# A change to a kernel

A Trainium2 kernel in raw Bass. Each change is traced through the code before it is run; then its result is given, and at the end why.

## The inputs

The reference program's inputs, by name, type and shape:

~~~text
x: float32 [64, 128, 128]
adj: float32 [64, 128, 128]
L0_gnn_w_se: float32 [3, 128]
L0_gnn_b_se: float32 [3]
L0_gnn_conv1_w: float32 [128, 128, 1]
L0_gnn_bn1_g: float32 [128]
L0_gnn_bn1_b: float32 [128]
L0_gnn_bn1_m: float32 [128]
L0_gnn_bn1_v: float32 [128]
L0_gnn_conv2_w: float32 [128, 128, 17]
L0_gnn_bn2_g: float32 [128]
L0_gnn_bn2_b: float32 [128]
L0_gnn_bn2_m: float32 [128]
L0_gnn_bn2_v: float32 [128]
L0_gnn_w_msg: float32 [128, 128]
L0_gnn_b_msg: float32 [128]
L0_gnn_w_ih: float32 [384, 256]
L0_gnn_b_ih: float32 [384]
L0_gnn_w_hh: float32 [384, 128]
L0_gnn_b_hh: float32 [384]
L1_gnn_weight: float32 [128, 128]
L1_gnn_bias: float32 [128]
~~~

## The kernel

This version passes the check below. Parts that the changes do not touch are left out, as marked.

~~~python
import concourse.bass as bass
from concourse import mybir
from contextlib import ExitStack
F32 = mybir.dt.float32
F32R = mybir.dt.float32r
ALU = mybir.AluOpType
ACT = mybir.ActivationFunctionType
AX = mybir.AxisListType
B, N, D = 64, 128, 128
GG = 4
W = GG * N
NG = B // GG
CG = 2 * GG
NS = NG // 2
TAPS = 17
PH = 4
QN = N // PH
QP = QN + 4
EPS = 1e-5
S = 3
MS = D + S
MP = MS + 1
SR = 4 * (S + 1)
XRING, ARING = 8, 6
V_G1, V_B1, V_M1, V_V1, V_G2, V_B2, V_M2, V_V2, V_IR, V_IZ, V_IN, V_HR, V_HZ, V_HN = range(14)
V_MASK = 14
NV = V_MASK + GG
A0, A1, A2, A3, T16, M22, M12, M32, M21, M23 = 0, 4, 8, 12, 16, 17, 21, 25, 29, 33
NW = 37
X12, X21, X32, X23, X11, X31, X13, X33, X22 = range(9)
def gnn_kernel(nc, x_in, adj_in, vec_in, early_in, conv_in, gate_in, late_in, bias_in, out):
    ctx = ExitStack()
    with ctx:
        def sb(name, shape, dt=F32):
            return ctx.enter_context(nc.sbuf_tensor(name, shape, dt))
        def pb(name, width=512):
            return ctx.enter_context(nc.psum_tensor(name, [128, width], F32))
        def sem(name):
            return ctx.enter_context(nc.semaphore(name))
# ... lines 40 to 57 left out
        w_l1, l1_bias = late[:, 0:D], late[:, D:2 * D].unsqueeze(1).to_broadcast([128, GG, D])
# ... lines 59 to 100 left out
        def piece(i):
            return work[:, i * W:(i + 1) * W]
# ... lines 103 to 105 left out
        x1 = [piece(6), piece(7)]
        h2 = [piece(8), piece(9)]
# ... lines 108 to 110 left out
        rs2 = [sb(f"rs2{i}", [128, GG]) for i in range(2)]
        nb2 = [sb(f"nb2{i}", [128, GG]) for i in range(2)]
        pF, pH, pP, pQ = pb("pF"), pb("pH"), pb("pP"), pb("pQ")
        pNR = pb("pNR", 1024)
        pN, pR = pNR[:, 0:W], pNR[:, W:2 * W]
        pZ, pI = pb("pZ"), pb("pI")
# ... lines 117 to 119 left out
        stored = [sem(f"stored{i}") for i in range(XRING)]
# ... lines 121 to 129 left out
        st1_set, mv1_set, ve1_set, rs1_set, nb1_set, hn_set = map(
            sem, ("st1_set", "mv1_set", "ve1_set", "rs1_set", "nb1_set", "hn_set"))
        hT_placed, hhi_set, hT_set, hlo_set = map(sem, ("hT_placed", "hhi_set", "hT_set", "hlo_set"))
        conv1_done, c1_set, pre_set, cxhi_set, cxlo_set = map(
            sem, ("conv1_done", "c1_set", "pre_set", "cxhi_set", "cxlo_set"))
        ms_done, s_set, sq_set, sv_set, svhi_set, svlo_set, pair_set, turned, left_set, right_set = map(
            sem, ("ms_done", "s_set", "sq_set", "sv_set", "svhi_set", "svlo_set", "pair_set", "turned",
                  "left_set", "right_set"))
        dist_done, exp_set, att_set, msg_set, nmp_done, nhi_set, nlo_set = map(
            sem, ("dist_done", "exp_set", "att_set", "msg_set", "nmp_done", "nhi_set", "nlo_set"))
        f_done = [sem(f"f{i}_done") for i in range(1, 6)]
        s1_set, s32_set, t_set, sumE_set, sumO_set, sum_half = map(
            sem, ("s1_set", "s32_set", "t_set", "sumE_set", "sumO_set", "sum_half"))
        ct_set, xchi_set, xclo_set = map(sem, ("ct_set", "xchi_set", "xclo_set"))
        hidden_done, r_done, z_done, i_done = map(sem, ("hidden_done", "r_done", "z_done", "i_done"))
        ghn_set, tr_set, tz_set, rh_set, v_set, nn_set, zh_set, zn_set, oT_set = map(
            sem, ("ghn_set", "tr_set", "tz_set", "rh_set", "v_set", "nn_set", "zh_set", "zn_set", "oT_set"))
        o_placed, x1_set, st2_set, mv2_set, ve2_set, rs2_set, nb2_set, h2_set, x1b_set = map(
            sem, ("o_placed", "x1_set", "st2_set", "mv2_set", "ve2_set", "rs2_set", "nb2_set", "h2_set", "x1b_set"))
        uT_done, uT_set, l1_done, out_set = map(sem, ("uT_done", "uT_set", "l1_done", "out_set"))
        def have(eng, s, n):
            if n > 0:
                eng.wait_ge(s, n)
        def xs(g, j=None):
            t = x_ring[:, g % XRING]
            return t if j is None else t[:, j * N:(j + 1) * N]
        def adjs(g, j=None):
            t = adj_ring[:, g % ARING]
            return t if j is None else t[:, j * N:(j + 1) * N]
        def half(pair_of, g):
            return pair_of[(g // 2) % 2][:, (g % 2) * W:(g % 2 + 1) * W]
        def graph(t, j):
            return t[:, j * N:(j + 1) * N]
        def turn_bank(g):
            return pI if g == 1 else pF
        def conv1_bank(g):
            return pQ if g == 1 else pH
        def rows_bank(g):
            return (pZ, pI)[g] if g < 2 else pF
        def dist_bank(g):
            return rows_bank(g) if g < 2 else (pH if g % 2 else pF)
        def z_bank(g):
            return pQ if g % 2 else pZ
        def taps(n, first=0):
            return slice(first * D, (first + n) * D)
        W_PARTS = (taps(5, T16), taps(8, M12), taps(8, M21), taps(8, A0), taps(8, A2))
        W_SUMS = (2, 2, 3, 0, 0)
        CX_PARTS = ((X22, X22 + 1), (X12, X21 + 1), (X32, X23 + 1), (X11, X31 + 1), (X13, X33 + 1))
        CX_PRES = (0, 1, 2, 4, 5)
        CX_FILLS = (0, 1, 2, 4, 4)
        def cx_source(k):
            return c1[:, 3:4] if k == 0 else px[:, CX_PARTS[k][0]:CX_PARTS[k][1]]
        block = ctx.enter_context(nc.Block())
        @block.sync
        def _(sp):
            def load_x(g):
                sp.dma_start(xs(g), x_in[:, g * W:(g + 1) * W]).then_inc(x_loaded[g % XRING], 16)
            def load_adj(g):
                sp.dma_start(adjs(g), adj_in[:, g * W:(g + 1) * W]).then_inc(adj_loaded[g % ARING], 16)
            load_x(0)
            sp.dma_start(early[:], early_in).then_inc(early_loaded, 16)
            load_x(1)
            sp.dma_start(conv[:, 0:TAPS * D], conv_in).then_inc(conv_loaded, 16)
            sp.dma_start(bias_raw, bias_in).then_inc(bias_loaded, 16)
            load_x(2)
            load_x(3)
            load_adj(0)
            load_adj(1)
            sp.dma_start(gate, gate_in).then_inc(gate_loaded, 16)
            load_adj(2)
            load_adj(3)
            load_x(4)
            for g in range(4, ARING):
                load_adj(g)
            sp.wait_ge(gate_split, 1)
            for g in range(5, XRING):
                load_x(g)
            for g in range(NG):
                if g + ARING < NG:
                    sp.wait_ge(uT_done, g + 1)
                    load_adj(g + ARING)
                sp.wait_ge(out_set, g + 1)
                sp.dma_start(out[:, g * W:(g + 1) * W], xs(g)).then_inc(stored[g % XRING], 16)
                if g + XRING < NG:
                    sp.wait_ge(stored[g % XRING], 16 * (g // XRING + 1))
                    load_x(g + XRING)
            for i in range(XRING):
                sp.wait_ge(stored[i], 16 * len(range(i, NG, XRING)))
        @block.tensor
        def _(pe):
            def split_product(acc, w_hi, w_lo, m_hi, m_lo, start, stop):
                pe.matmul(acc, w_hi, m_hi, start=start, stop=False)
                pe.matmul(acc, w_hi, m_lo, start=False, stop=False)
                return pe.matmul(acc, w_lo, m_hi, start=False, stop=stop)
            def product(acc, side, x, weights):
                for j, w in enumerate(weights):
                    last = split_product(acc[:, side * CG * QN:(side + 1) * CG * QN],
                                         conv_hi[:, w * D:(w + 1) * D], conv_lo[:, w * D:(w + 1) * D],
                                         cx_hi[:, x, :, j:j + QN], cx_lo[:, x, :, j:j + QN],
                                         start=j == 0, stop=j == len(weights) - 1)
                return last
            def four(first, more=False):
                return list(range(first, first + 4)) + ([T16] if more else [])
            def gate_part(acc, part, which, m_hi, m_lo, start, stop):
                w = slice((3 * part + which) * D, (3 * part + which + 1) * D)
                return split_product(acc, gate_hi[:, w], gate_lo[:, w], m_hi, m_lo, start, stop)
            def keep_clock(n):
                for _ in range(n):
                    pe.matmul(pP[:, 0:N], ident[:], ident[:], start=True, stop=True)
            def x_turn(g):
                have(pe, hn_set, g + 1)
                if g % 2 == 0:
                    have(pe, nlo_set, g if g > 2 else 0)
                    have(pe, hlo_set, 1 if g == 2 else 0)
                elif g > 1:
                    have(pe, hlo_set, g)
                for j in range(GG):
                    last = pe.transpose(graph(turn_bank(g), j), graph(hn[g % 2], j), ident[:])
                last.then_inc(hT_placed, 1)
            def conv1(g):
                if g == 0:
                    pe.wait_ge(early_split, 1)
                have(pe, hlo_set, g + 1)
                if g % 2 == 0:
                    have(pe, x1_set, g - 3)
                if g > 1:
                    have(pe, c1_set, g)
                split_product(conv1_bank(g)[:], early_hi[:], early_lo[:], half(h_hi, g), half(h_lo, g), True, True)\
                    .then_inc(conv1_done, 1)
            def messages(g):
# ... lines 260 to 281 left out
            def distances(g):
# ... lines 283 to 286 left out
                pe.matmul(dist_bank(g)[:], left[:], right[:].rearrange("r g n -> r (g n)"),
                          start=True, stop=True).then_inc(dist_done, 1)
            def neighbour_sums(g):
                have(pe, att_set, g + 1)
# ... lines 291 to 298 left out
                last.then_inc(nmp_done, 1)
            def gates_h(g):
                if g == 0:
                    pe.wait_ge(gate_split, 1)
                if g % 2 == 0:
                    have(pe, msg_set, min(g + 4, NG))
                    have(pe, out_set, g - 1)
                else:
                    have(pe, ghn_set, g)
                gate_part(pN, 2, 2, half(h_hi, g), half(h_lo, g), True, True).then_inc(hidden_done, 1)
                if g % 2:
                    have(pe, tr_set, g)
                gate_part(pR, 2, 0, half(h_hi, g), half(h_lo, g), True, False)
                if g == 0:
                    have(pe, nlo_set, 2)
                gate_part(z_bank(g)[:], 2, 1, half(h_hi, g), half(h_lo, g), True, False)
            def gates_n(g):
                have(pe, nlo_set, g + 1)
                gate_part(pR, 1, 0, half(n_hi, g), half(n_lo, g), False, False)
                gate_part(z_bank(g)[:], 1, 1, half(n_hi, g), half(n_lo, g), False, False)
                if g % 2:
                    have(pe, v_set, g)
                else:
                    have(pe, out_set, g)
                gate_part(pI[:], 1, 2, half(n_hi, g), half(n_lo, g), True, False)
            def gates_c(g):
                have(pe, xclo_set, g + 2 - g % 2)
                j = slice(g % 2 * GG, (g % 2 + 1) * GG)
                m_hi = xc_hi[:, :, j].rearrange("p k g m -> p g k m")
                m_lo = xc_lo[:, :, j].rearrange("p k g m -> p g k m")
                gate_part(pR, 0, 0, m_hi, m_lo, False, True).then_inc(r_done, 1)
                gate_part(pI[:], 0, 2, m_hi, m_lo, False, True).then_inc(i_done, 1)
                gate_part(z_bank(g)[:], 0, 1, m_hi, m_lo, False, True).then_inc(z_done, 1)
            def back_bank(g):
                return pI if g % 2 else pZ
            def o_turn(g):
                have(pe, oT_set, g + 1)
                if g % 2 == 0:
                    have(pe, exp_set, min(g + 4, NG))
                else:
                    have(pe, v_set, g + 1)
                bank = pI if g % 2 else pH
                for j in range(GG):
                    last = pe.transpose(graph(bank, j), graph(zh[g % 2], j), ident[:])
                last.then_inc(o_placed, 1)
            def adj_h2(g):
                have(pe, h2_set, g + 1)
                have(pe, tz_set, g + 1)
                for j in range(GG):
                    last = pe.matmul(graph(back_bank(g), j), graph(h2[g % 2], j), adjs(g, j), start=True, stop=True)
                last.then_inc(uT_done, 1)
            def layer2(g):
                if g == 0:
                    pe.wait_ge(late_loaded, 16)
                have(pe, uT_set, g + 1)
                for j in range(GG):
                    last = pe.matmul(graph(back_bank(g), j), graph(h2[g % 2], j), w_l1, start=True, stop=True)
                last.then_inc(l1_done, 1)
            def opening():
                pe.wait_ge(ident_set, 1)
                keep_clock(17)
                x_turn(0)
                x_turn(1)
                keep_clock(9)
                conv1(0)
                conv1(1)
                messages(0)
                pe.wait_ge(w_split, 1)
                pe.wait_ge(cxlo_set, 1)
                product(pP, 0, X22, four(M22, True))
                messages(1)
                rows_turn(0)
                pe.wait_ge(w_split, 2)
                pe.wait_ge(cxlo_set, 2)
                product(pP, 1, X12, four(M12, True)).then_inc(f_done[0], 1)
                distances(0)
                rows_turn(1)
                pe.wait_ge(w_split, 3)
                product(pQ, 0, X21, four(M21, True))
                x_turn(2)
                distances(1)
                neighbour_sums(0)
                pe.wait_ge(cxlo_set, 3)
                product(pQ, 1, X23, four(M23)).then_inc(f_done[1], 1)
                conv1(2)
                messages(2)
                x_turn(3)
                neighbour_sums(1)
                pe.wait_ge(s1_set, 1)
                product(pP, 0, X32, four(M32)).then_inc(f_done[2], 1)
                conv1(3)
                messages(3)
                pe.wait_ge(w_split, 5)
                pe.wait_ge(cxlo_set, 5)
                pe.wait_ge(t_set, 1)
                product(pQ, 0, X11, four(A0, True))
                rows_turn(2)
                product(pQ, 1, X13, four(A2)).then_inc(f_done[3], 1)
                distances(2)
                pe.wait_ge(s32_set, 1)
                rows_turn(3)
                product(pP, 0, X31, four(A1))
                distances(3)
                neighbour_sums(2)
                product(pP, 1, X33, four(A3)).then_inc(f_done[4], 1)
                neighbour_sums(3)
                for g in range(2):
                    gates_h(g)
                    gates_n(g)
                    gates_c(g)
            def step(t):
                a, b, p, q, pp, qq = 2 * t + 2, 2 * t + 3, 2 * t, 2 * t + 1, 2 * t - 2, 2 * t - 1
                front, middle = t + 1 < NS, t < NS
                if front:
                    x_turn(a)
                o_turn(pp)
                if middle:
                    have(pe, cxlo_set, 5 * t + 1)
                    have(pe, ct_set, 2 * t)
                    product(pP, 0, X22, four(M22, True))
                if front:
                    conv1(a)
                    messages(a)
                    x_turn(b)
                if middle:
                    have(pe, cxlo_set, 5 * t + 2)
                    product(pP, 1, X12, four(M12, True)).then_inc(f_done[0], 1)
                o_turn(qq)
                if front:
                    conv1(b)
                    messages(b)
                    rows_turn(a)
                if middle:
                    have(pe, tz_set, 2 * t)
                    product(pQ, 0, X21, four(M21, True))
                if front:
                    distances(a)
                adj_h2(pp)
                if middle:
                    have(pe, cxlo_set, 5 * t + 3)
                    product(pQ, 1, X23, four(M23)).then_inc(f_done[1], 1)
                if front:
                    rows_turn(b)
                layer2(pp)
                if middle:
                    have(pe, s1_set, t + 1)
                    product(pP, 0, X32, four(M32)).then_inc(f_done[2], 1)
                adj_h2(qq)
                if front:
                    distances(b)
                    neighbour_sums(a)
                if middle:
                    have(pe, cxlo_set, 5 * t + 5)
                    have(pe, t_set, t + 1)
                    product(pQ, 0, X11, four(A0, True))
                layer2(qq)
                if middle:
                    product(pQ, 1, X13, four(A2)).then_inc(f_done[3], 1)
                if front:
                    neighbour_sums(b)
                if middle:
                    have(pe, s32_set, t + 1)
                    product(pP, 0, X31, four(A1))
                    product(pP, 1, X33, four(A3)).then_inc(f_done[4], 1)
                    for g in (p, q):
                        gates_h(g)
                        gates_n(g)
                        gates_c(g)
            opening()
            for t in range(1, NS + 1):
                step(t)
        @block.scalar
        def _(act):
            def split_hi(t, k):
                have(act, c1_set if k == 0 else pre_set, 2 * t + 2 if k == 0 else 5 * t + CX_PRES[k])
                have(act, f_done[CX_FILLS[k]], t)
                act.activation(cx_hi[:, CX_PARTS[k][0]:CX_PARTS[k][1]], cx_source(k), ACT.Copy).then_inc(cxhi_set, 1)
            def round_w(k):
                have(act, wsum_set, W_SUMS[k])
                act.activation(conv_hi[:, W_PARTS[k]], conv[:, W_PARTS[k]], ACT.Copy).then_inc(w_rounded, 1)
            def first(g):
                have(act, nb1_set, g // 2)
                have(act, hT_placed, g - 1)
                for j in range(GG):
                    i = (g % 2) * GG + j
                    last = act.activation(graph(hn[g % 2], j), xs(g, j), ACT.Identity, bias=nb1[:, i:i + 1],
                                          scale=rs1[:, i:i + 1])
                last.then_inc(hn_set, 1)
            def hidden(g):
                have(act, hT_placed, g + 1)
                act.activation(half(h_hi, g), turn_bank(g)[:], ACT.Relu).then_inc(hhi_set, 1)
                have(act, zh_set, g - 3)
                act.activation(half(hT, g), turn_bank(g)[:], ACT.Relu).then_inc(hT_set, 1)
            def conv1_out(g):
                if g == 0:
# ... lines 494 to 500 left out
                act.activation(c1[:, :, j, 2:2 + QN].rearrange("p k g m -> p g k m"),
                               conv1_bank(g)[:].rearrange("p (g k m) -> p g k m", g=GG, k=PH), ACT.Relu,
                               bias=bn_b[:, 0:1], scale=bn_a[:, 0:1]).then_inc(c1_set, 1)
            def messages(g):
                have(act, s_set, g + 1)
# ... lines 506 to 508 left out
            def left_rows(g):
                have(act, turned, g + 1)
                have(act, dist_done, g)
                if g == 0:
                    act.wait_ge(rows_zero, 2)
                act.activation(left[0:GG * SR, :], rows_bank(g)[0:GG * SR, 0:N], ACT.Copy).then_inc(left_set, 1)
            def decay(g):
                have(act, dist_done, g + 1)
                have(act, nmp_done, g - 1)
                act.activation(att[g % 2], dist_bank(g)[:], ACT.Exp, scale=-1.0).then_inc(exp_set, 1)
            def sums_hi(g):
                have(act, nmp_done, g + 1)
                act.activation(half(n_hi, g), rows_bank(g)[:], ACT.Copy).then_inc(nhi_set, 1)
            def second(g):
                have(act, nb2_set, g + 1)
                for j in range(GG):
                    last = act.activation(graph(h2[g % 2], j), graph(x1[g % 2], j), ACT.Relu,
                                          bias=nb2[g % 2][:, j:j + 1], scale=rs2[g % 2][:, j:j + 1])
                last.then_inc(h2_set, 1)
            def turned_up(g):
                have(act, uT_done, g + 1)
                act.activation(h2[g % 2], (pI if g % 2 else pZ)[:], ACT.Copy).then_inc(uT_set, 1)
            def conv_round(t, e):
                have(act, ct_set, 2 * t + e + 1)
                act.activation(xc_hi[:, 2 * e:2 * e + 2], base[e][:], ACT.Relu).then_inc(xchi_set, 1)
            def hidden_gate(g):
                have(act, hidden_done, g + 1)
                have(act, oT_set, g - 1)
                act.activation(cand[g % 2], pN, ACT.Identity, bias=hn_b[:, 0:1], scale=0.5).then_inc(ghn_set, 1)
            def reset_gate(g):
                have(act, r_done, g + 1)
                have(act, rh_set, g)
                act.activation(tr, pR, ACT.Tanh, bias=rz_b[:, 0:1], scale=0.5).then_inc(tr_set, 1)
            def update_gate(g):
                have(act, z_done, g + 1)
                have(act, zn_set, g)
                act.activation(tz, z_bank(g)[:], ACT.Tanh, bias=rz_b[:, 1:2], scale=0.5).then_inc(tz_set, 1)
            def candidate(g):
                have(act, v_set, g + 1)
                act.activation(cand[g % 2], cand[g % 2], ACT.Tanh, bias=vec[:, V_IN:V_IN + 1], scale=1.0)\
                   .then_inc(nn_set, 1)
            def scaled_first(t):
                have(act, f_done[0], t + 1)
                have(act, sumE_set, t)
                act.activation(s22[:], pP[:, 0:CG * QN], ACT.Identity, bias=bn_half[:, 0:1], scale=bn_a[:, 1:2])
                act.activation(s12[:], pP[:, CG * QN:2 * CG * QN], ACT.Identity, bias=bn_half[:, 0:1],
                               scale=bn_a[:, 1:2]).then_inc(s1_set, 1)
            def scaled_third(t):
                have(act, f_done[2], t + 1)
                have(act, sumO_set, t)
                act.activation(s32[:], pP[:, 0:CG * QN], ACT.Identity, bias=bn_half[:, 0:1],
                               scale=bn_a[:, 1:2]).then_inc(s32_set, 1)
            def gates(t):
                p, q = 2 * t, 2 * t + 1
                conv_round(t, 0)
                hidden_gate(p)
                conv_round(t, 1)
                if t + 1 < NS:
                    split_hi(t + 1, 3)
                    split_hi(t + 1, 4)
                reset_gate(p)
                candidate(p)
                update_gate(p)
                if t == 0:
                    first(4)
                    first(5)
                hidden_gate(q)
                reset_gate(q)
                update_gate(q)
            def opening():
                act.dma_start(vec[:], vec_in).then_inc(vec_loaded, 16)
                act.dma_start(late[:], late_in).then_inc(late_loaded, 16)
                act.wait_ge(half_set, 1)
                act.activation(warm[:], neg_half[:, 0:1], ACT.Tanh)
                act.wait_ge(early_loaded, 16)
                act.activation(early_hi[:], early[:, 0:D], ACT.Copy).then_inc(early_rounded, 1)
                hidden(0)
                hidden(1)
                act.wait_ge(bias_loaded, 16)
                act.activation(bias_r[:], bias_raw, ACT.Copy).then_inc(bias_rounded, 1)
                conv1_out(0)
                round_w(0)
                conv1_out(1)
                split_hi(0, 0)
                messages(0)
                round_w(1)
                split_hi(0, 1)
                left_rows(0)
                messages(1)
                round_w(2)
                decay(0)
                split_hi(0, 2)
                left_rows(1)
                first(2)
                first(3)
                scaled_first(0)
                round_w(3)
                hidden(2)
                decay(1)
                round_w(4)
                sums_hi(0)
                conv1_out(2)
                hidden(3)
                split_hi(0, 3)
                split_hi(0, 4)
                messages(2)
                sums_hi(1)
                act.wait_ge(gate_loaded, 16)
                act.activation(gate_hi[:], gate, ACT.Copy).then_inc(gate_rounded, 1)
                scaled_third(0)
                conv1_out(3)
                messages(3)
                left_rows(2)
                decay(2)
                left_rows(3)
                split_hi(1, 0)
                split_hi(1, 1)
                decay(3)
                sums_hi(2)
                split_hi(1, 2)
                sums_hi(3)
                gates(0)
            def step(t):
                a, b, pp, qq = 2 * t + 2, 2 * t + 3, 2 * t - 2, 2 * t - 1
                front, middle = t + 1 < NS, t < NS
                if front:
                    hidden(a)
                candidate(qq)
                if front:
                    conv1_out(a)
                    messages(a)
                    hidden(b)
                second(pp)
                if middle:
                    scaled_first(t)
                if front:
                    conv1_out(b)
                    left_rows(a)
                    messages(b)
                    decay(a)
                turned_up(pp)
                second(qq)
                if front:
                    left_rows(b)
                    split_hi(t + 1, 0)
                    split_hi(t + 1, 1)
                if middle:
                    scaled_third(t)
                turned_up(qq)
                if front:
                    decay(b)
                    sums_hi(a)
                    split_hi(t + 1, 2)
                if t + 2 < NS:
                    first(a + 2)
                    first(b + 2)
                if front:
                    sums_hi(b)
                if middle:
                    gates(t)
            opening()
            for t in range(1, NS + 1):
                step(t)
        def pre(eng, t, k):
            if k == 1:
                have(eng, c1_set, 2 * t + 2)
            elif k > 3:
                have(eng, pre_set, 5 * t + 3)
            have(eng, cxlo_set, 5 * t)
            if k == 1:
                last = eng.tensor_tensor(px[:, X12:X21 + 1], c1[:, 1:3], c1[:, 3:4].to_broadcast([128, 2, CG, QP]),
                                         ALU.subtract)
            elif k == 2:
                last = eng.tensor_tensor(px[:, X32:X23 + 1, :, 0:QP - 1], c1[:, 0:3:2, :, 1:QP],
                                         c1[:, 3:4, :, 0:QP - 1].to_broadcast([128, 2, CG, QP - 1]), ALU.subtract)
            elif k == 3:
                last = eng.tensor_tensor(ac[:], c1[:, 0:2], c1[:, 2:3].to_broadcast([128, 2, CG, QP]), ALU.subtract)
            elif k == 4:
                last = eng.tensor_tensor(px[:, X11:X31 + 1], ac[:], px[:, X12:X32 + 1:2], ALU.subtract)
            else:
                last = eng.tensor_tensor(px[:, X13:X33 + 1, :, 0:QP - 1], ac[:, :, :, 1:QP],
                                         px[:, X12:X32 + 1:2, :, 0:QP - 1], ALU.subtract)
            last.then_inc(pre_set, 1)
        @block.vector
        def _(dve):
            def normalise1(groups):
# ... lines 695 to 697 left out
                for g in groups:
                    dve.wait_ge(x_loaded[g % XRING], 16 * (g // XRING + 1))
                for g, j, i in lanes:
                    last = dve.bn_stats(st1[:, i, :], xs(g, j))
# ... lines 702 to 706 left out
                dve.wait_ge(mv1_set, n)
                dve.tensor_scalar(ve1[:, lane], mv1[:, lane, 1], EPS, None, ALU.add).then_inc(ve1_set, 1)
            def shift1(groups):
                n = (groups[-1] + 1) if groups[0] < 2 else groups[-1] // 2 + 2
# ... lines 711 to 726 left out
            def pairs(g):
# ... lines 728 to 734 left out
                dve.wait_ge(sq_set, g + 1)
                dve.tensor_reduce(sv[:, :, S], sq[:], AX.X, ALU.add).then_inc(sv_set, 1)
                dve.wait_ge(sv_set, g + 1)
                dve.tensor_copy(svx[:, :, 0, :], sv[:]).then_inc(svhi_set, 1)
# ... lines 739 to 758 left out
            def masked(g):
                dve.wait_ge(adj_loaded[g % ARING], 16 * (g // ARING + 1))
                have(dve, exp_set, g + 1)
                dve.tensor_tensor(att[g % 2], att[g % 2], adjs(g), ALU.mult).then_inc(att_set, 1)
            def sums_lo(g):
                have(dve, nhi_set, g + 1)
                dve.tensor_tensor(half(n_lo, g), rows_bank(g)[:], half(n_hi, g).bitcast(F32), ALU.subtract).then_inc(nlo_set, 1)
# ... lines 766 to 770 left out
            def split_w(k):
                have(dve, w_rounded, k + 1)
                dve.tensor_tensor(conv_lo[:, W_PARTS[k]], conv[:, W_PARTS[k]], conv_hi[:, W_PARTS[k]].bitcast(F32),
                                  ALU.subtract).then_inc(w_split, 1)
            def blend_start(g):
                have(dve, ghn_set, g + 1)
                have(dve, tr_set, g + 1)
                dve.scalar_tensor_tensor(cand[g % 2], tr, 1.0, cand[g % 2], ALU.add, ALU.mult).then_inc(rh_set, 1)
                have(dve, rh_set, g + 1)
                have(dve, i_done, g + 1)
                dve.tensor_tensor(cand[g % 2], pI[:], cand[g % 2], ALU.add).then_inc(v_set, 1)
                have(dve, tz_set, g + 1)
                have(dve, o_placed, g - 1)
                dve.scalar_tensor_tensor(zh[g % 2], tz, 1.0, half(hT, g), ALU.add, ALU.mult).then_inc(zh_set, 1)
            def blend_end(g):
                have(dve, nn_set, g + 1)
                dve.scalar_tensor_tensor(cand[g % 2], tz, 1.0, cand[g % 2], ALU.subtract, ALU.mult).then_inc(zn_set, 1)
                have(dve, zn_set, g + 1)
                dve.tensor_tensor(zh[g % 2], zh[g % 2], cand[g % 2], ALU.subtract).then_inc(oT_set, 1)
            def residual(g):
                have(dve, o_placed, g + 1)
                have(dve, out_set, g - 1)
                dve.scalar_tensor_tensor(x1[g % 2], (pI if g % 2 else pH)[:], 0.5, xs(g), ALU.mult, ALU.add)\
                   .then_inc(x1_set, 1)
            def normalise2(g):
                have(dve, x1_set, g + 1)
                for j in range(GG):
                    last = dve.bn_stats(st2[:, j, :], graph(x1[g % 2], j))
                last.then_inc(st2_set, 1)
                dve.wait_ge(st2_set, g + 1)
                for j in range(GG):
                    last = dve.bn_aggr(mv2[g % 2][:, j, :], st2[:, j, :])
                last.then_inc(mv2_set, 1)
                dve.wait_ge(mv2_set, g + 1)
                dve.tensor_scalar(ve2[g % 2][:], mv2[g % 2][:, :, 1], EPS, None, ALU.add).then_inc(ve2_set, 1)
            def shift2(g):
                dve.wait_ge(rs2_set, g + 1)
                dve.scalar_tensor_tensor(nb2[g % 2][:], mv2[g % 2][:, :, 0], -1.0, rs2[g % 2][:], ALU.mult, ALU.mult)\
                   .then_inc(nb2_set, 1)
            def finish(g):
                have(dve, l1_done, g + 1)
                have(dve, x1b_set, g + 1)
                dve.tensor_tensor(xs(g), (pI if g % 2 else pZ)[:], x1[g % 2], ALU.add).then_inc(out_set, 1)
            def conv_out(t, e):
                have(dve, f_done[3 + e], t + 1)
                have(dve, (sumE_set, sumO_set)[e], t + 1)
                dve.scalar_tensor_tensor(base[e][:], (pQ, pP)[e][:].rearrange("p (s g m) -> p s g m", s=2, g=CG),
                                         bn_a[:, 1:2], base[e][:], ALU.mult, ALU.add).then_inc(ct_set, 1)
            def conv_lo_out(t, e):
                have(dve, xchi_set, 2 * t + e + 1)
                dve.scalar_tensor_tensor(xc_lo[:, 2 * e:2 * e + 2], base[e][:], 0.0,
                                         xc_hi[:, 2 * e:2 * e + 2].bitcast(F32), ALU.max, ALU.subtract)\
                   .then_inc(xclo_set, 1)
            def between(t):
                have(dve, f_done[1], t + 1)
                have(dve, s1_set, t + 1)
                have(dve, xclo_set, 2 * t)
                dve.scalar_tensor_tensor(base[1][:].rearrange("p s g m -> p s (g m)"),
                                         pQ[:].rearrange("p (s w) -> p s w", s=2), bn_a[:, 1:2],
                                         s22[:].unsqueeze(1).to_broadcast([128, 2, CG * QN]), ALU.mult, ALU.add)\
                   .then_inc(t_set, 1)
            def gates(t):
                p = 2 * t
                conv_out(t, 0)
                conv_lo_out(t, 0)
                conv_out(t, 1)
                conv_lo_out(t, 1)
                if t == 0:
                    sums_lo(3)
                if t == 0:
                    normalise1([4, 5])
                if t + 1 < NS:
                    split_lo(t + 1, 3)
                    split_lo(t + 1, 4)
                blend_start(p)
                if t == 0:
                    shift1([4, 5])
                blend_end(p)
                if t + 3 < NS:
                    normalise1([p + 6, p + 7])
            def opening():
                normalise1([0])
                normalise1([1])
                dve.wait_ge(early_rounded, 1)
                dve.tensor_tensor(early_lo[:], early[:, 0:D], early_hi[:].bitcast(F32), ALU.subtract)\
                   .then_inc(early_split, 1)
                apply1(0)
                apply1(1)
                hidden_lo(0)
                hidden_lo(1)
                dve.wait_ge(bias_rounded, 1)
                dve.tensor_tensor(bias_r[32:64, :], bias_raw[32:64], bias_r[32:64, :].bitcast(F32), ALU.subtract)\
                   .then_inc(bias_split, 1)
                split_w(0)
                split_lo(0, 0)
                pairs(0)
                normalise1([2, 3])
                split_w(1)
                split_lo(0, 1)
                pairs(1)
                right_rows(0)
                split_w(2)
                split_lo(0, 2)
                shift1([2, 3])
                masked(0)
                right_rows(1)
                split_w(3)
                hidden_lo(2)
                masked(1)
                sums_lo(0)
                split_w(4)
                between(0)
                hidden_lo(3)
                pairs(2)
                split_lo(0, 3)
                split_lo(0, 4)
                sums_lo(1)
                dve.wait_ge(gate_rounded, 1)
                dve.tensor_tensor(gate_lo[:], gate, gate_hi[:].bitcast(F32), ALU.subtract).then_inc(gate_split, 1)
                pairs(3)
                right_rows(2)
                masked(2)
                right_rows(3)
                split_lo(1, 0)
                split_lo(1, 1)
                masked(3)
                sums_lo(2)
                split_lo(1, 2)
                gates(0)
            def step(t):
                a, b, pp, qq = 2 * t + 2, 2 * t + 3, 2 * t - 2, 2 * t - 1
                front, middle = t + 1 < NS, t < NS
                blend_start(qq)
                if front:
                    hidden_lo(a)
                residual(pp)
                blend_end(qq)
                if t + 2 < NS:
                    shift1([2 * t + 4, 2 * t + 5])
                normalise2(pp)
                if front:
                    pairs(a)
                    hidden_lo(b)
                shift2(pp)
                residual(qq)
                normalise2(qq)
                if front:
                    right_rows(a)
                shift2(qq)
                if front:
                    pairs(b)
                    masked(a)
                if middle:
                    between(t)
                if front:
                    right_rows(b)
                finish(pp)
                if front:
                    split_lo(t + 1, 0)
                    split_lo(t + 1, 1)
                    masked(b)
                    sums_lo(a)
                    split_lo(t + 1, 2)
                finish(qq)
                if front:
                    sums_lo(b)
                if middle:
                    gates(t)
            opening()
            for t in range(1, NS + 1):
                step(t)
        @block.gpsimd
        def _(pool):
            pool.memset(ident[:], 0.0).then_inc(ident_zero, 1)
            pool.memset(neg_half[:], -0.5).then_inc(half_set, 1)
            pool.wait_ge(ident_zero, 1)
            pool.affine_select(out=ident[:], in_=ident[:], compare_op=ALU.not_equal, fill=1.0, base=0,
                               pattern=[[-1, 128]], channel_multiplier=1).then_inc(ident_set, 1)
            pool.memset(ones_r[:].bitcast(F32), 1.0).then_inc(rows_zero, 1)
            pool.memset(px[:, X32:X23 + 1, :, QP - 1:QP], 0.0)
            pool.memset(px[:, X13:X33 + 1, :, QP - 1:QP], 0.0)
            pool.memset(pair[:, 0, :, :, 1, S:S + 1], 1.0)
            pool.memset(pair[:, 1, :, :, 0, S:S + 1], 1.0).then_inc(ones_set, 1)
            pool.memset(c1[:], 0.0).then_inc(pads_set, 1)
            def scale1(groups):
                n = (groups[-1] + 1) if groups[0] < 2 else groups[-1] // 2 + 2
                lane = slice(groups[0] % 2 * GG, (groups[-1] % 2 + 1) * GG)
                pool.wait_ge(ve1_set, n)
                have(pool, hn_set, groups[0] if groups[0] > 1 else 0)
                pool.tensor_tensor(rs1[:, lane], ve1[:, lane], neg_half[:, lane], ALU.pow).then_inc(rs1_set, 1)
            def scale2(g):
                pool.wait_ge(ve2_set, g + 1)
                have(pool, h2_set, g - 1)
                pool.tensor_tensor(rs2[g % 2][:], ve2[g % 2][:], neg_half[:, 0:GG], ALU.pow).then_inc(rs2_set, 1)
            def pairs_of(c):
                return vec[:, c:c + V_G2 - V_G1 + 1:V_G2 - V_G1]
# ... lines 967 to 969 left out
            pool.wait_ge(vec_loaded, 16)
            pool.tensor_scalar(bn_v[:], pairs_of(V_V1), EPS, None, ALU.add).then_inc(bnv_set, 1)
            pool.tensor_tensor(rz_s[:], vec[:, V_IR:V_IZ + 1], vec[:, V_HR:V_HZ + 1], ALU.add).then_inc(rzs_set, 1)
            pool.tensor_scalar(hn_b[:], vec[:, V_HN:V_HN + 1], 0.5, None, ALU.mult)
            pool.wait_ge(bnv_set, 1)
# ... lines 975 to 986 left out
            scale1([1])
            pool.wait_ge(hn_set, 2)
            pool.wait_ge(conv_loaded, 16)
            pool.tensor_tensor(conv[:, taps(8, M12)], conv[:, taps(8, A0)], conv[:, taps(8, A2)], ALU.add)\
                .then_inc(wsum_set, 1)
            pool.wait_ge(wsum_set, 1)
            pool.tensor_tensor(conv[:, taps(4, M22)], conv[:, taps(4, M12)], conv[:, taps(4, M32)], ALU.add)\
                .then_inc(wsum_set, 1)
            two = conv[:, taps(16, A0)].rearrange("p (a b w) -> p a b w", a=2, b=2)
            pool.tensor_tensor(conv[:, taps(8, M21)].rearrange("p (a w) -> p a w", a=2), two[:, :, 0], two[:, :, 1],
                               ALU.add).then_inc(wsum_set, 1)
            def with_bias(g):
                have(pool, h2_set, g + 1)
                if g == 0:
                    pool.wait_ge(late_loaded, 16)
                pool.tensor_tensor(x1[g % 2].rearrange("p (g d) -> p g d", g=GG), x1[g % 2].rearrange("p (g d) -> p g d", g=GG),
                                   l1_bias, ALU.add).then_inc(x1b_set, 1)
            def own(t, e):
                phases = hT[t % 2][:].rearrange("p (g k m) -> p k g m", g=CG, k=PH)
                return phases[:, 2 * e:2 * e + 2]
            def sums(t):
                pool.wait_ge(t_set, t + 1)
                have(pool, xclo_set, 2 * t)
                pool.tensor_tensor(base[0][:], base[1][:], own(t, 0), ALU.add).then_inc(sum_half, 1)
                pool.wait_ge(sum_half, 3 * t + 1)
                pool.tensor_tensor(base[0][:].rearrange("p s g m -> p s (g m)"),
                                   base[0][:].rearrange("p s g m -> p s (g m)"),
                                   s12[:].unsqueeze(1).to_broadcast([128, 2, CG * QN]), ALU.add)\
                    .then_inc(sumE_set, 1)
                pool.tensor_tensor(base[1][:], base[1][:], own(t, 1), ALU.add).then_inc(sum_half, 2)
                pool.wait_ge(sum_half, 3 * t + 3)
                pool.wait_ge(s32_set, t + 1)
# ... lines 1019 to 1022 left out
            def opening():
                pre(pool, 0, 1)
                pre(pool, 0, 2)
                scale1([2, 3])
                pre(pool, 0, 3)
                pre(pool, 0, 4)
                pre(pool, 0, 5)
                sums(0)
                pool.wait_ge(pair_set, 4)
                for k in range(1, 6):
                    pre(pool, 1, k)
                scale1([4, 5])
            def step(t):
                pp, qq = 2 * t - 2, 2 * t - 1
                front, middle = t + 1 < NS, t < NS
                if t + 2 < NS:
                    scale1([2 * t + 4, 2 * t + 5])
                scale2(pp)
                scale2(qq)
                if front:
                    pool.wait_ge(pair_set, 2 * t + 4)
                with_bias(pp)
                if front:
                    pre(pool, t + 1, 1)
                    pre(pool, t + 1, 2)
                with_bias(qq)
                if front:
                    pre(pool, t + 1, 3)
                if middle:
                    sums(t)
                if front:
                    pre(pool, t + 1, 4)
                    pre(pool, t + 1, 5)
            opening()
            for t in range(1, NS + 1):
                step(t)
def kernel(**inputs):
    import numpy as np
    import concourse.bacc as bacc
    from concourse.bass_utils import run_bass_kernel_spmd
    p = {k: np.asarray(v) for k, v in inputs.items()}
    f = {k.removeprefix("L0_gnn_"): v for k, v in p.items()}
    mask = np.concatenate([np.zeros((GG * SR, GG), np.float32), np.repeat(np.eye(GG, dtype=np.float32), SR, axis=0)])
    vec = np.stack([f["bn1_g"], f["bn1_b"], f["bn1_m"], f["bn1_v"], f["bn2_g"], f["bn2_b"], f["bn2_m"], f["bn2_v"],
                    *f["b_ih"].reshape(3, D), *f["b_hh"].reshape(3, D)], axis=1)
    row = np.concatenate([f["b_msg"], f["b_se"], np.zeros(1, np.float32)])
    bias = np.zeros((128, 2 * MP), np.float32)
    bias[0] = bias[32] = np.tile(row, 2)
    by_phase = (QN, 2, 2)
    x = p["x"].reshape(B, *by_phase, D).transpose(3, 2, 1, 0, 4)
    adj = p["adj"].reshape(B, *by_phase, *by_phase).transpose(6, 5, 4, 0, 3, 2, 1)
    order = [4 * j + r for r in range(4) for j in range(4)] + [16]
    arrays = {
        "x_in": x.reshape(N, B * D),
        "adj_in": adj.reshape(N, B * N),
        "vec_in": np.concatenate([vec, mask], axis=1),
        "early_in": np.concatenate([f["conv1_w"][:, :, 0].T, f["w_msg"].T, f["w_se"].T], axis=1),
        "conv_in": f["conv2_w"][:, :, order].transpose(1, 2, 0).reshape(D, TAPS * D),
        "gate_in": np.concatenate([f["w_ih"][:, 0:D].T, f["w_ih"][:, D:2 * D].T, f["w_hh"].T], axis=1),
        "late_in": np.concatenate([p["L1_gnn_weight"], np.broadcast_to(p["L1_gnn_bias"], (128, D))], axis=1),
        "bias_in": bias,
    }
    arrays = {k: np.ascontiguousarray(a) for k, a in arrays.items()}
    nc = bacc.Bacc("TRN2", target_bir_lowering=False, num_devices=1)
    args = [nc.dram_tensor(k, a.shape, F32, kind="ExternalInput").ap() for k, a in arrays.items()]
    out = nc.dram_tensor("out", (N, B * D), F32, kind="ExternalOutput").ap()
    gnn_kernel(nc, *args, out)
    r = run_bass_kernel_spmd(nc, [arrays], core_ids=[0])
    y = r.results[0]["out"].reshape(2, 2, QN, B, D)
    return y.transpose(3, 2, 1, 0, 4).reshape(B, N, D)
~~~

## The check

Each version is built for the chip and then run in the instruction-level simulator with its race detector on. The run must end, and the outputs must be finite and agree with the reference within bounds. A version can fail by a data race, a semaphore race, a deadlock, NaN or inf, wrong values, a read of memory that it has not written, or a refusal by the build. The simulator fills memory that was never written with NaN and refuses most reads of bytes that still belong to an earlier tile.

## Change 1, to the kernel above

~~~diff
--- before.py
+++ after.py
@@ -147,6 +147,8 @@
         o_placed, x1_set, st2_set, mv2_set, ve2_set, rs2_set, nb2_set, h2_set, x1b_set = map(
             sem, ("o_placed", "x1_set", "st2_set", "mv2_set", "ve2_set", "rs2_set", "nb2_set", "h2_set", "x1b_set"))
         uT_done, uT_set, l1_done, out_set = map(sem, ("uT_done", "uT_set", "l1_done", "out_set"))
+        h2_half, uT_half_done, uT_half_set, l1_half, out_half = map(
+            sem, ("h2_half", "uT_half_done", "uT_half_set", "l1_half", "out_half"))
         def have(eng, s, n):
             if n > 0:
                 eng.wait_ge(s, n)
@@ -160,6 +162,11 @@
             return pair_of[(g // 2) % 2][:, (g % 2) * W:(g % 2 + 1) * W]
         def graph(t, j):
             return t[:, j * N:(j + 1) * N]
+        END = NG - 1
+        def back(g):
+            return (pI if g % 2 else pZ)[:]
+        def two(t, e):
+            return t[:, 2 * e * N:2 * (e + 1) * N]
         def turn_bank(g):
             return pI if g == 1 else pF
         def conv1_bank(g):
@@ -208,13 +215,19 @@
                 if g + ARING < NG:
                     sp.wait_ge(uT_done, g + 1)
                     load_adj(g + ARING)
+                if g == END:
+                    sp.wait_ge(out_half, 1)
+                    sp.dma_start(two(out[:, g * W:(g + 1) * W], 0), two(xs(g), 0)).then_inc(stored[g % XRING], 16)
+                    sp.wait_ge(out_set, NG)
+                    sp.dma_start(two(out[:, g * W:(g + 1) * W], 1), two(xs(g), 1)).then_inc(stored[g % XRING], 16)
+                    continue
                 sp.wait_ge(out_set, g + 1)
                 sp.dma_start(out[:, g * W:(g + 1) * W], xs(g)).then_inc(stored[g % XRING], 16)
                 if g + XRING < NG:
                     sp.wait_ge(stored[g % XRING], 16 * (g // XRING + 1))
                     load_x(g + XRING)
             for i in range(XRING):
-                sp.wait_ge(stored[i], 16 * len(range(i, NG, XRING)))
+                sp.wait_ge(stored[i], 16 * (len(range(i, NG, XRING)) + (i == END % XRING)))
         @block.tensor
         def _(pe):
             def split_product(acc, w_hi, w_lo, m_hi, m_lo, start, stop):
@@ -236,6 +249,23 @@
             def keep_clock(n):
                 for _ in range(n):
                     pe.matmul(pP[:, 0:N], ident[:], ident[:], start=True, stop=True)
+            def end_pass(e):
+                if e == 0:
+                    pe.wait_ge(h2_half, 1)
+                    have(pe, tz_set, END + 1)
+                else:
+                    have(pe, h2_set, END + 1)
+                for j in (2 * e, 2 * e + 1):
+                    last = pe.matmul(graph(back_bank(END), j), graph(h2[END % 2], j), adjs(END, j), start=True, stop=True)
+                last.then_inc(uT_done if e else uT_half_done, 1)
+            def end_layer2(e):
+                if e == 0:
+                    pe.wait_ge(uT_half_set, 1)
+                else:
+                    have(pe, uT_set, END + 1)
+                for j in (2 * e, 2 * e + 1):
+                    last = pe.matmul(graph(back_bank(END), j), graph(h2[END % 2], j), w_l1, start=True, stop=True)
+                last.then_inc(l1_done if e else l1_half, 1)
             def x_turn(g):
                 have(pe, hn_set, g + 1)
                 if g % 2 == 0:
@@ -460,13 +490,28 @@
                     have(pe, s32_set, t + 1)
                     product(pP, 0, X31, four(A1))
                     product(pP, 1, X33, four(A3)).then_inc(f_done[4], 1)
-                    for g in (p, q):
-                        gates_h(g)
-                        gates_n(g)
-                        gates_c(g)
+                    gates_h(p)
+                    gates_n(p)
+                    gates_c(p)
+                    gates_h(q)
+                    if not front:
+                        o_turn(p)
+                    gates_n(q)
+                    gates_c(q)
+            def ending():
+                have(pe, ct_set, 2 * NS)
+                keep_clock(8)
+                o_turn(END)
+                adj_h2(END - 1)
+                layer2(END - 1)
+                end_pass(0)
+                end_pass(1)
+                end_layer2(0)
+                end_layer2(1)
             opening()
-            for t in range(1, NS + 1):
+            for t in range(1, NS):
                 step(t)
+            ending()
         @block.scalar
         def _(act):
             def split_hi(t, k):
@@ -527,7 +572,7 @@
                 last.then_inc(h2_set, 1)
             def turned_up(g):
                 have(act, uT_done, g + 1)
-                act.activation(h2[g % 2], (pI if g % 2 else pZ)[:], ACT.Copy).then_inc(uT_set, 1)
+                act.activation(h2[g % 2], back(g), ACT.Copy).then_inc(uT_set, 1)
             def conv_round(t, e):
                 have(act, ct_set, 2 * t + e + 1)
                 act.activation(xc_hi[:, 2 * e:2 * e + 2], base[e][:], ACT.Relu).then_inc(xchi_set, 1)
@@ -567,8 +612,8 @@
                     split_hi(t + 1, 3)
                     split_hi(t + 1, 4)
                 reset_gate(p)
+                update_gate(p)
                 candidate(p)
-                update_gate(p)
                 if t == 0:
                     first(4)
                     first(5)
@@ -666,9 +711,24 @@
                     sums_hi(b)
                 if middle:
                     gates(t)
+            def ending():
+                candidate(END)
+                second(END - 1)
+                turned_up(END - 1)
+                have(act, nb2_set, END + 1)
+                for j in range(GG):
+                    last = act.activation(graph(h2[END % 2], j), graph(x1[END % 2], j), ACT.Relu,
+                                          bias=nb2[END % 2][:, j:j + 1], scale=rs2[END % 2][:, j:j + 1])
+                    if j % 2:
+                        last.then_inc(h2_set if j == GG - 1 else h2_half, 1)
+                act.wait_ge(uT_half_done, 1)
+                act.activation(two(h2[END % 2], 0), two(back(END), 0), ACT.Copy).then_inc(uT_half_set, 1)
+                have(act, uT_done, END + 1)
+                act.activation(two(h2[END % 2], 1), two(back(END), 1), ACT.Copy).then_inc(uT_set, 1)
             opening()
-            for t in range(1, NS + 1):
+            for t in range(1, NS):
                 step(t)
+            ending()
         def pre(eng, t, k):
             if k == 1:
                 have(eng, c1_set, 2 * t + 2)
@@ -810,7 +870,7 @@
             def finish(g):
                 have(dve, l1_done, g + 1)
                 have(dve, x1b_set, g + 1)
-                dve.tensor_tensor(xs(g), (pI if g % 2 else pZ)[:], x1[g % 2], ALU.add).then_inc(out_set, 1)
+                dve.tensor_tensor(xs(g), back(g), xs(g), ALU.add).then_inc(out_set, 1)
             def conv_out(t, e):
                 have(dve, f_done[3 + e], t + 1)
                 have(dve, (sumE_set, sumO_set)[e], t + 1)
@@ -936,9 +996,26 @@
                     sums_lo(b)
                 if middle:
                     gates(t)
+            def ending():
+                p = END - 1
+                residual(p)
+                normalise2(p)
+                blend_start(END)
+                shift2(p)
+                blend_end(END)
+                residual(END)
+                normalise2(END)
+                finish(p)
+                shift2(END)
+                have(dve, x1b_set, END + 1)
+                dve.wait_ge(l1_half, 1)
+                dve.tensor_tensor(two(xs(END), 0), two(back(END), 0), two(xs(END), 0), ALU.add).then_inc(out_half, 1)
+                have(dve, l1_done, END + 1)
+                dve.tensor_tensor(two(xs(END), 1), two(back(END), 1), two(xs(END), 1), ALU.add).then_inc(out_set, 1)
             opening()
-            for t in range(1, NS + 1):
+            for t in range(1, NS):
                 step(t)
+            ending()
         @block.gpsimd
         def _(pool):
             pool.memset(ident[:], 0.0).then_inc(ident_zero, 1)
@@ -996,10 +1073,10 @@
             pool.tensor_tensor(conv[:, taps(8, M21)].rearrange("p (a w) -> p a w", a=2), two[:, :, 0], two[:, :, 1],
                                ALU.add).then_inc(wsum_set, 1)
             def with_bias(g):
-                have(pool, h2_set, g + 1)
+                have(pool, x1_set, g + 1)
                 if g == 0:
                     pool.wait_ge(late_loaded, 16)
-                pool.tensor_tensor(x1[g % 2].rearrange("p (g d) -> p g d", g=GG), x1[g % 2].rearrange("p (g d) -> p g d", g=GG),
+                pool.tensor_tensor(xs(g).rearrange("p (g d) -> p g d", g=GG), x1[g % 2].rearrange("p (g d) -> p g d", g=GG),
                                    l1_bias, ALU.add).then_inc(x1b_set, 1)
             def own(t, e):
                 phases = hT[t % 2][:].rearrange("p (g k m) -> p k g m", g=CG, k=PH)
@@ -1053,9 +1130,15 @@
                 if front:
                     pre(pool, t + 1, 4)
                     pre(pool, t + 1, 5)
+            def ending():
+                scale2(END - 1)
+                with_bias(END - 1)
+                scale2(END)
+                with_bias(END)
             opening()
-            for t in range(1, NS + 1):
+            for t in range(1, NS):
                 step(t)
+            ending()
 def kernel(**inputs):
     import numpy as np
     import concourse.bacc as bacc
~~~

### Trace

**Step 1. The diff in order.**
- Five semaphores are added: `h2_half`, `uT_half_done`, `uT_half_set`, `l1_half`, `out_half`.
- `END` = 15, `back(g)` (pI odd, pZ even) and `two(t, e)` (columns 0:256 or 256:512).
- sync: the last store becomes two DMAs, and the final wait on `stored[7]` grows.
- tensor: `end_pass(e)` and `end_layer2(e)` work on pI in halves. `o_turn(p)` moves between `gates_h(q)` and `gates_n(q)` when `front` is false. `ending()` replaces step 8.
- scalar: `update_gate(p)` now precedes `candidate(p)`. `ending()` splits group 15's normalisation and its pI copy.
- vector: `finish` adds `xs(g)` instead of x1. `ending()` is reordered, and the last add is halved.
- gpsimd: `with_bias` waits on `x1_set` and writes `xs(g)`. `ending()` is new.

**Step 2. Names and shapes.** In the gpsimd body `two = conv[...]` is a local of that function, and its `ending()` never calls `two`. The vector, scalar and sync bodies use the outer function. `two(xs(15), e)` is [128, 256] and the pI halves match. Each halved add has one PSUM input and one SBUF input, both FP32, which is legal on VectorE.

**Step 3. Store counts.** `stored[7]` gets 16 from g = 7 and 2 × 16 from g = 15, so 48. The wait is 16 * (2 + 1) = 48. The two last DMAs share a semaphore, but the only wait after them needs the full total, so no partial count can meet it.

**Step 4. The swap of `update_gate(p)` and `candidate(p)`.** Could it deadlock? `update_gate(p)` needs `z_done` p+1 and `zn_set` p. For t = 3, p = 6: `zn_set` reaches 6 in `blend_end(5)`, placed in VectorE's step 3 before `gates(3)`. Its `nn_set` 6 comes from `candidate(5)` at the start of ScalarE's step 3. For t = 0 the wait is absent. tz's earlier reader is ordered by `zn_set`; `candidate(p)` still waits for `v_set`. `blend_start` increments `v_set` before waiting for `tz_set`. No cycle appears.

**Step 5. `o_turn(14)` inside step 7.** It waits for `oT_set` 15 and `exp_set` min(18, 16) = 16. `oT_set` 15 needs `nn_set` 15, `v_set` 15, `i_done` 15 and `z_done` 15, all fed by `gates_c(14)`, which is earlier on TensorE. pH's previous reader, `residual(12)`, gave `x1_set` 13, and VectorE itself waited for that in `normalise2(12)` before it reached `blend_end(14)`. Then `gates_n(15)` waits `v_set` 15, which is already given. This move is ordered.

**Step 6. `with_bias` without `h2_set`.** It reads x1 beside ScalarE's and VectorE's reads of x1, read against read. It writes `xs(g)`, whose last reader `residual(g)` is complete at `x1_set` g+1. `finish(g)` waits `x1b_set` g+1 before reading and rewriting `xs(g)`. `residual(g+2)` overwrites x1 only after `out_set` g+1, which rests on `x1b_set` g+1 and on `l1_done`, hence on `h2_set`. For g = 14 that is `out_set` 13. `rs2` is guarded by the remaining `have(pool, h2_set, g - 1)`.

**Step 7. Does the ending run through?**
- VectorE: `residual(14)` gets `o_placed` 15 from the moved turn. `blend_start(15)` gets `ghn_set`, `tr_set`, `tz_set` 16 from ScalarE's step 7. `shift2(14)` gets `rs2_set` 15. `blend_end(15)` gets `nn_set` 16 from `candidate(15)`, first in ScalarE's ending.
- TensorE: `ct_set` 16 is the 16th increment, so pP is free for `keep_clock(8)`. `o_turn(15)` follows `oT_set` 16. `adj_h2(14)` needs `h2_set` 15, and `layer2(14)` needs `uT_set` 15 from `turned_up(14)`.
- ScalarE then waits `nb2_set` 16, available after `finish(14)` and `shift2(15)`. `finish(14)` has `l1_done` 15 and `x1b_set` 15.
- The half semaphores each have one increment and one wait of 1. No deadlock is seen.

**Step 8. h2 bytes in halves.** ScalarE overwrites h2 half 0 after `uT_half_done`, so the two matmuls that read it are complete. Half 1 is overwritten after `uT_done` 16. `end_layer2(0)` reads half 0 after `uT_half_set`, and half 1 waits `uT_set` 16. The SBUF side is sound.

**Step 9. First entry into pI.** Does `end_pass(0)` overwrite pI while `residual(15)` reads it? `h2_half` follows `nb2_set` 16, which follows `residual(15)`, so that is closed.

**Step 10. pI shared by the halves.** pI is [128, 512] FP32, 2 KiB per partition, one bank. Both halves cover all four quadrants. Who holds the bank after `uT_half_done`?
- ScalarE: its fourth activation gives `h2_set` 16. Then come `act.wait_ge(uT_half_done, 1)` and the read of `two(back(END), 0)`, pI columns 0:256.
- TensorE: `end_pass(0)` gives `uT_half_done`. Then `end_pass(1)` does only `have(pe, h2_set, END + 1)` and writes pI columns 256:512.

Does anything order that read against those writes? `end_pass(1)` does not wait for `uT_half_set`, and ScalarE's half-0 read does not wait for `uT_done`. Both become ready once `end_pass(0)` is complete and `h2_set` is 16. The bytes are disjoint, but the bank and the quadrants are the same. The Trainium skill's PSUM page says that a TensorE write together with a ScalarE access in one bank and quadrant raises a collision, disjoint columns included, and that PSUM must be guarded by bank rather than by address.

**Step 11. Two more overlaps.** `end_layer2(0)` waits `uT_half_set` 1 and writes pI columns 0:256, while ScalarE, after `uT_done` 16, reads columns 256:512. `uT_done` 16 is already given by the earlier `end_pass(1)`, so the two are unordered. Next, VectorE waits `l1_half` 1 and reads pI columns 0:256, while `end_layer2(1)` waits only `uT_set` 16 and writes columns 256:512. That pair is unordered as well.

**Step 12. Is this overlap used elsewhere in printed code?** `product(pP, 0, X32)` waits `s1_set`, whose increment sits on the second of the two pP reads. `product(pQ, 0, X11)` waits `t_set`, after the whole pQ read. pN and pR fill separate 2 KiB halves of pNR. These keep one engine per bank; the new ending is the printed place that splits a bank between engines. `hidden_lo`, `right_rows` and others are partly left out and are not judged.

**Step 13. Weighing.** The swap, the moved turn, the bias move and the counts close. The one fault is the missing order on bank pI in group 15, met first between `end_pass(1)` and ScalarE's half-0 read, then again in step 11's pairs. No value depends on it byte-wise, so the forecast is a PSUM bank conflict, reported as a race. What uncertainty remains is whether the checker compares banks or only bytes.

Verdict before the run: it fails with a data race (chance of passing: 27 in 100).

### Result

The version failed with a data race.

~~~text
PsumBankConflict: PSUM bank conflict (core 0): Activation READ(pI) and the earlier PE WRITE(pI) both use PSUM bank 7, partitions 0-31, and nothing orders them: the earlier instruction is PE instruction #1918 and engine Activation is only synchronized with PE instructions through #1916.
Prior Instruction I-2533 :  PE Matmult out=[dt.float32@pI_set+384:[[512, 128], [1, 128]]] in=[dt.float32@adj_ring_set+1920:[[3072, 128], [1, 128]], dt.float32@work_set+4992:[[5120, 128], [1, 128]]] start_tensor_calc=True stop_tensor_calc=True tile_size=(128, 128) tile_position=(0, 0)  update:S[uT_done]++1
Current Instruction I-3408 : ACT Activation wait:S[uT_half_done]>=1 out=[dt.float32@work_set+4608:[[5120, 128], [1, 256]]] in=[dt.float32@pI_set:[[512, 128], [1, 256]], 0, 1, 0] func=ActivationFunctionType.Copy  update:S[uT_half_set]++1
~~~

## Trying a fix

Step 10 found it: #1918 (I-2533, column 384, `uT_done`) is the last matmul of `end_pass(1)`, and I-3408 is ScalarE's half-0 copy, ordered only through #1916. The halves need separate banks, which also closes step 11's two pairs; extra waits would serialise them.

~~~diff
--- before.py
+++ after.py
@@ -164,4 +164,6 @@
             return t[:, j * N:(j + 1) * N]
         END = NG - 1
+        def end_bank(e):
+            return pQ if e else pI
         def back(g):
             return (pI if g % 2 else pZ)[:]
@@ -257,5 +259,5 @@
                     have(pe, h2_set, END + 1)
                 for j in (2 * e, 2 * e + 1):
-                    last = pe.matmul(graph(back_bank(END), j), graph(h2[END % 2], j), adjs(END, j), start=True, stop=True)
+                    last = pe.matmul(graph(end_bank(e), j), graph(h2[END % 2], j), adjs(END, j), start=True, stop=True)
                 last.then_inc(uT_done if e else uT_half_done, 1)
             def end_layer2(e):
@@ -265,5 +267,5 @@
                     have(pe, uT_set, END + 1)
                 for j in (2 * e, 2 * e + 1):
-                    last = pe.matmul(graph(back_bank(END), j), graph(h2[END % 2], j), w_l1, start=True, stop=True)
+                    last = pe.matmul(graph(end_bank(e), j), graph(h2[END % 2], j), w_l1, start=True, stop=True)
                 last.then_inc(l1_done if e else l1_half, 1)
             def x_turn(g):
@@ -723,7 +725,7 @@
                         last.then_inc(h2_set if j == GG - 1 else h2_half, 1)
                 act.wait_ge(uT_half_done, 1)
-                act.activation(two(h2[END % 2], 0), two(back(END), 0), ACT.Copy).then_inc(uT_half_set, 1)
+                act.activation(two(h2[END % 2], 0), two(end_bank(0), 0), ACT.Copy).then_inc(uT_half_set, 1)
                 have(act, uT_done, END + 1)
-                act.activation(two(h2[END % 2], 1), two(back(END), 1), ACT.Copy).then_inc(uT_set, 1)
+                act.activation(two(h2[END % 2], 1), two(end_bank(1), 1), ACT.Copy).then_inc(uT_set, 1)
             opening()
             for t in range(1, NS):
@@ -1010,7 +1012,7 @@
                 have(dve, x1b_set, END + 1)
                 dve.wait_ge(l1_half, 1)
-                dve.tensor_tensor(two(xs(END), 0), two(back(END), 0), two(xs(END), 0), ALU.add).then_inc(out_half, 1)
+                dve.tensor_tensor(two(xs(END), 0), two(end_bank(0), 0), two(xs(END), 0), ALU.add).then_inc(out_half, 1)
                 have(dve, l1_done, END + 1)
-                dve.tensor_tensor(two(xs(END), 1), two(back(END), 1), two(xs(END), 1), ALU.add).then_inc(out_set, 1)
+                dve.tensor_tensor(two(xs(END), 1), two(end_bank(1), 1), two(xs(END), 1), ALU.add).then_inc(out_set, 1)
             opening()
             for t in range(1, NS):
~~~

Half 0 stays in pI and half 1 moves to pQ, so the unordered pairs no longer share a bank. The last reader of pQ is `update_gate(15)`, and `end_pass(0)` already waits for `tz_set` 16 before `end_pass(1)` writes there. No count and no PSUM allocation changes. Within each half the existing semaphores order every write and read. The remaining risk is a later fault in the stores or adds that the first stop hid. Chance of passing: 90 in 100.

The patched version passed the check.

The run confirms that separate banks clear the conflict and that no later fault was hidden; the patched version was not run on a chip. The patch cures the fault: no semaphore or wait is added, and the overlaps of the halves, step 10's one and step 11's two among them, stay. It gives up the single bank pI for group 15, taking pQ once `tz_set` 16 frees it. No run tested the layer 2 hunks alone, so they are not separately proven. No further printed place needs mending.

## Why change 1 failed

The deciding rule, one bank and quadrant for one engine at a time, comes from the message and from the Trainium skill's PSUM page. In the passing kernel group 15 ran whole: `turned_up` waited `uT_done`, `layer2` waited `uT_set`, and `finish` waited `l1_done`.

A chip would be harmed if the accesses overlap: that page reports error 1004, and mostly wrong data for the reader.

The trace in hindsight. The forecast was right, and step 10 decided it.

One slip, harmless: step 6 says "For g = 14 that is `out_set` 13". By its own formula, g+1, the value is 15, and a `residual(16)` does not exist; `residual(14)` waits `out_set` 13, which is the case g = 12.

The doubt in step 13, whether banks or only bytes are compared, is settled: banks count.

The two overlaps of step 11 follow from the printed waits, but the message does not name them. In the patched version they remain as overlaps, without a shared bank. Step 12 left the partly omitted functions unjudged.

To carry over. When a change splits work on one PSUM tile into halves so that TensorE can run ahead of ScalarE or VectorE, check that the halves lie in different banks or different 32-partition quadrants, or that a semaphore orders each ScalarE or VectorE access against the other half's matmuls and against the other engine's accesses, reads included; disjoint columns do not separate them.
